# Cross-attention with layer norms, then a routed top-4 mixture of experts

A Trainium2 kernel in raw Bass, and a series of changes to it. Each change is traced through the code, then its result is given.

The attention part runs eight rows through a software pipeline: in step s the tensor engine scores row s, subtracts row maxima from rows s and s-1, projects row s-2 and ranks the expert choices of row s-3. Scores live in PSUM banks 0 to 3, and banks 4 to 7 hold transposes, projections and ranks that the scalar and vector engines copy out. The vector engine finds maxima and the top four experts, the scalar engine takes exponentials and copies, and GpSimd scatters token rows into `routed` by indirect DMA from a ring of `SLOTS` buffers. Afterwards tiles are loaded back into `xt`, run through the expert matmuls, stored and summed with their weights. Every hand-over between engines is a counted semaphore written by hand.

## The inputs

The reference program's inputs, by name, type and shape:

~~~text
x: float32 [8, 128, 128]
ctx_1024: float32 [8, 128, 128]
L0_xattn_wq: float32 [128, 128]
L0_xattn_bq: float32 [128]
L0_xattn_wk: float32 [128, 128]
L0_xattn_bk: float32 [128]
L0_xattn_wv: float32 [128, 128]
L0_xattn_bv: float32 [128]
L0_xattn_wo: float32 [128, 128]
L0_xattn_bo: float32 [128]
L0_ffn_norm_scale: float32 [128]
L0_ffn_gate_w: float32 [32, 128]
L0_ffn_gate_b: float32 [32]
L0_ffn_w1: float32 [32, 256, 128]
L0_ffn_b1: float32 [32, 256]
L0_ffn_w2: float32 [32, 128, 128]
L0_ffn_b2: float32 [32, 128]
~~~

## The kernel

This version passes the check below. Parts that the changes do not touch are left out, as marked.

~~~python
from contextlib import ExitStack
import numpy as np
import concourse.bass as bass
from concourse import mybir
F32 = mybir.dt.float32
BF16 = mybir.dt.bfloat16
I32 = mybir.dt.int32
U32 = mybir.dt.uint32
ALU = mybir.AluOpType
ACT = mybir.ActivationFunctionType
AX = mybir.AxisListType
P = 128
B = 8
D = 128
H = 16
DK = D // H
G = 4
HP = H // 2
E = 32
K = 4
FF = 128
TOK = B * P
C = 64
UNITS = 64
TILES = 48
PAIRS = TILES // 2
FIRST = E
SINGLES = E // 2
DOUBLE = UNITS - TILES
WB = 8
PE_ROWS = (1, 3, 5, 7)
U = 4
ITEMS = [(0,), (1,)] + [(2 * q, 2 * q + 1) for q in range(1, PAIRS)]
START = 3
BEFORE = [sum(map(len, ITEMS[:i])) for i in range(len(ITEMS) + 1)]
PARTS = ((0, 1), (1, 4), (4, 8))
ROW = D + 4
LIMIT = 7.0
ROUND = 3.0 * 2.0 ** 22
ALPHA = 1.702
EPS = 1e-5
C_ID, C_TRI, C_IOTA, C_BASE, C_CODE, C_P, C_DUMMY = 0, 128, 256, 288, 320, 352, 353
C_PAIR = C_DUMMY + TILES
C_NEXT, C_HALF, C_PART, C_MASK = C_PAIR + 1, C_PAIR + 2, C_PAIR + 3, C_PAIR + 4
C_BQ, C_BK, C_BV, C_END = C_MASK + 4, C_MASK + 8, C_MASK + 9, C_MASK + 11
C_BQF = C_MASK + 10
GH = H // G
SLOTS = 3
SUMMED = B - 3
def sent_back(i):
    return 16 * sum(len(ITEMS[j]) for j in range(i % U, i + 1, U))
def fetched(q):
    return 32 * (q // U + 1) - (16 if q % U == 0 else 0)
# ... lines 54 to 74 left out
def blank_rows():
    r = np.zeros((C, E, ROW), np.float32)
    r[:, :, D] = K * TOK + C * np.arange(E)[None, :] + np.arange(C)[:, None]
    return r
def build(nc, x, ctxT, wqkvT, woT, bo, scale, gateT, gate_b, w12T, b12, blank, consts, out):
    ctx = ExitStack()
    def sb(name, shape, dt=F32):
        return ctx.enter_context(nc.sbuf_tensor(name, shape, dt))
    def sem(name):
        return ctx.enter_context(nc.semaphore(name))
    with ctx:
        routed = nc.dram_tensor("routed", (E * TOK, ROW), F32, kind="Internal").ap()
        returned = nc.dram_tensor("returned", (K * TOK + C * E + TILES * P, D), F32, kind="Internal").ap()
# ... lines 88 to 138 left out
        rs2 = sb("rs2", [P, 1])
        xr = sb("xr", [P, B, D])
        st3 = sb("st3", [P, B, 6])
        mv3 = sb("mv3", [P, B, 2])
        ve3 = sb("ve3", [P, B])
        rs3 = sb("rs3", [P, B])
        a3 = sb("a3", [P, B])
        c3 = sb("c3", [P, B])
        tmp = sb("tmp", [P, D])
        rows = sb("rows", [P, SLOTS, K, ROW])
        tT = sb("tT", [P, P])
        top = sb("top", [P, B, 8])
        topi = sb("topi", [P, 8], U32)
        ew = sb("ew", [P, B, K])
        sw = sb("sw", [P, B])
        rsw = sb("rsw", [P, B])
        w_all = sb("w_all", [P, B, K])
        hot = sb("hot", [P, K, E])
        m_bf = sb("m_bf", [P, B - SUMMED, E], BF16)
        m_sum = sb("m_sum", [P, E], BF16)
        pl_hot = sb("pl_hot", [P, K, E])
        pos = sb("pos", [P, SLOTS, K], U32)
        cnt = sb("cnt", [UNITS, E])
        share = sb("share", [UNITS, E])
        whole = sb("whole", [UNITS, E])
        nt = sb("nt", [UNITS, E])
        ones_e = sb("ones_e", [UNITS, E])
        incl = sb("incl", [UNITS, E])
        excl = sb("excl", [UNITS, E])
        past = sb("past", [UNITS, E])
        plan = sb("plan", [UNITS, 4])
# ... lines 170 to 173 left out
        cnt_i = sb("cnt_i", [UNITS, 1])
        a_i = sb("a_i", [UNITS, 1])
        m_i = sb("m_i", [UNITS, 1])
        r0_i = sb("r0_i", [UNITS, 1])
        diag = sb("diag", [UNITS, 4, UNITS])
        tab = sb("tab", [1, 2, UNITS], I32)
        inv = sb("inv", [P, 3, TILES])
        aside = sb("aside", [P, TILES])
        xt = sb("xt", [P, TILES, ROW])
        xtT = sb("xtT", [P, 2, 2, P])
        glu = sb("glu", [P, 2, 2, FF])
        lin = sb("lin", [P, 2, 2, FF])
        sg = sb("sg", [P, 2, 2, FF])
        gs = sb("gs", [P, 2, 2, FF])
        hid = sb("hid", [P, 2, 2, FF])
        hidT = sb("hidT", [P, 2, 2, P])
        dest_all = sb("dest_all", [P, TILES], U32)
        fin = w12_sb[:, :, :].rearrange("p e c -> p (e c)")[:, 0:B * K * D].rearrange("p (b k d) -> p b k d", b=B, k=K)
        acc = y_all
        y_slots = [pT[:, i // 2, 1, 2 * (i % 2):2 * (i % 2) + 2, :] for i in range(U)]
        scores = [ctx.enter_context(nc.psum_tensor(f"scores{i}", [P, 1024], F32)) for i in range(2)]
        bank = [scores[0][:, 0:512], scores[0][:, 512:1024], scores[1][:, 0:512], scores[1][:, 512:1024]]
        bank += [ctx.enter_context(nc.psum_tensor(f"bank{i}", [P, 512], F32))[:, :] for i in range(4, 8)]
        mT_ps = [bank[4][:, 0:P], bank[6][:, 0:P]]
        v_ps = bank[7][:, 0:2 * D].rearrange("p (r d) -> p r d", r=2)
        onT_ps = bank[4][:, P:2 * P]
        wo_ps = bank[5][:, P:P + D]
        tT_ps = bank[5][:, 2 * P:3 * P]
        g_ps = bank[5][:, 3 * P:3 * P + E]
        rank_ps = bank[6][:, 2 * P:2 * P + E]
        bo_ps = bank[5][:, 0:P]
        tT_late = bank[1][:, 0:P]
        g_late = bank[0][:, 0:E]
        cst_ld = sem("cst_ld")
        qa_mm = sem("qa_mm")
# ... lines 209 to 319 left out
        def counts_of(e):
            return m_bf[:, max(e - SUMMED, 0), :]
        def table(engine, kind, row, start, count, top):
            _, vals = nc.values_load_multi_w_load_instructions(
                tab[0:1, row, bass.ds(start, count)], engines=(kind,), min_val=0, max_val=top,
                skip_runtime_bounds_check_because="the plan clamps the expert to E-1 and the row to the expert's")
            return list(vals)
        def load_starts(engine, j):
            starts = routed.rearrange("(e r) c -> r e c", e=E)[0:C]
            if j >= 2:
                engine.wait_ge(xs_ld[j % 2], 16 * (j // 2))
            engine.dma_start(xt[C:P, 4 * j:4 * j + 4, :], starts[:, 4 * j:4 * j + 4, :]).then_inc(xs_ld[j % 2], 16)
        def load_kept(engine, b):
            src = returned[0:K * TOK, :].rearrange("(b p k) d -> b p k d", k=K, p=P)
            engine.dma_start(fin[:, b, :, :], src[b]).then_inc(fin_ld[b], 16)
        def store_out(engine, b):
            engine.wait_ge(acc_done[b], K)
            engine.dma_start(out[b * P:(b + 1) * P, :], acc[:, b, :]).then_inc(out_st, 16)
        def weighted_sum(engine, bs):
            engine.wait_ge(w_done, 1)
            engine.wait_ge(xr_done, B)
            for k in range(K):
                for b in bs:
                    if k:
                        engine.wait_ge(acc_done[b], k)
                    else:
                        engine.wait_ge(fin_ld[b], 16)
                    engine.scalar_tensor_tensor(out=acc[:, b, :], in0=fin[:, b, k, :], scalar=w_all[:, b, k:k + 1],
                                                in1=acc[:, b, :] if k else xr[:, b, :],
                                                op0=ALU.mult, op1=ALU.add).then_inc(acc_done[b], 1)
        @block.sync
        def _(sp):
# ... lines 352 to 368 left out
            for i in range(SLOTS):
                sp.wait_ge(sent[i], 16 * K * len(range(i, B, SLOTS)))
            for q in range(PAIRS):
                d = q - SINGLES
# ... lines 373 to 384 left out
                for h in range(2):
                    landed = first_ld if q == 0 and h == 0 else xa_ld[q % U]
                    sp.dma_start(xt[0:C, 2 * q + h, :], routed[bass.ds(row_q[h], C), :]).then_inc(landed, 16)
                if q % 2 == 1 and 1 < q < SINGLES - 1:
                    load_starts(sp, (q + 1) // 2)
                if d >= 0:
                    if d >= 2:
                        sp.wait_ge(xb_ld[d % 2], 32 * (d // 2))
                    for h in range(2):
                        sp.dma_start(xt[C:P, 2 * q + h, :], routed[bass.ds(row_d[2 + h], C), :]).then_inc(xb_ld[d % 2], 16)
            for i in range(len(ITEMS) - U, len(ITEMS)):
                sp.wait_ge(back[i % U], sent_back(i))
# ... lines 397 to 402 left out
        def _(pool):
            pool.memset(half_neg[:, :], -0.5).then_inc(pool_set, 1)
            pool.memset(v_ext[:, :, :, :], 0.0).then_inc(pool_set, 1)
            pool.memset(mx[:, :, :], 0.0).then_inc(pool_set, 1)
            pool.memset(rows[:, :, :, D:ROW], 0.0).then_inc(pool_set, 1)
            pool.memset(bias_tab[:, :], 0.0).then_inc(btab_set, 1)
            pool.memset(aside[:, :], 0.0).then_inc(btab_set, 1)
            pool.wait_ge(pool_set, 4)
            pool.memset(v_ext[:, :, :, DK:DK + 1], 1.0).then_inc(pool_set, 1)
            def root_one(i):
                lo, hi = PARTS[i]
                pool.wait_ge(ve1_done, i + 1)
                pool.tensor_tensor(rs1[:, lo:hi], ve1[:, lo:hi], half_neg[:, 0:hi - lo], ALU.pow).then_inc(rs1_done, 1)
            def add_bo(lo, hi):
                pool.wait_ge(bo_done, 1)
                for b in range(lo, hi):
                    pool.tensor_tensor(xbo[:, b, :], x_sb[:, b, :], bo_full[:, :], ALU.add).then_inc(xbo_done, 1)
            root_one(0)
            root_one(1)
            pool.wait_ge(cst_ld, 16)
            pool.tensor_scalar(m_sum[:, :], cst[:, C_BASE:C_BASE + E], 1.0 / P, None, ALU.mult).then_inc(msum_done, 1)
            pool.tensor_scalar(less_base[:, :], cst[:, C_BASE:C_BASE + E], -1.0 / P, None, ALU.mult).then_inc(msum_done, 1)
            pool.tensor_scalar(oh_first[:, :], cst[:, C_IOTA:C_IOTA + E], cst[:, C_PART:C_PART + 1], None,
                               ALU.is_equal).then_inc(btab_set, 1)
            for i in range(3):
                pool.wait_ge(x_ld[i], 16)
            root_one(2)
            pool.wait_ge(s_mm[0], 2)
            pool.wait_ge(btab_part, 1)
            pool.tensor_tensor(b_res[:, 0, :], b_sb[0:2 * E, :], bias_tab[0:2 * E, :], ALU.subtract).then_inc(bres_done, 1)
            pool.wait_ge(s_mm[0], 3)
            add_bo(0, B // 2)
            pool.wait_ge(s_mm[1], 3)
            add_bo(B // 2, B)
            def split_again():
                pool.wait_ge(s_mm[0], 4)
                pool.wait_ge(btab_part, 2)
                pool.wait_ge(bres_done, 1)
                pool.tensor_tensor(b_res[0:E, 1, :], b_res[0:E, 0, :], bias_tab[0:E, :], ALU.subtract).then_inc(bres_done, 1)
            def scatter(r, ks):
                pool.wait_ge(rows_done, r + 1)
                pool.wait_ge(pos_done, r + 1)
                pool.wait_ge(filled, 16)
                pool.sem_inc(pool_turn, 1)
                for k in ks:
                    pool.indirect_dma_start(
                        out=routed, out_offset=bass.IndirectOffsetOnAxis(ap=pos[:, r % SLOTS, k:k + 1], axis=0),
                        in_=rows[:, r % SLOTS, k, :], in_offset=None).then_inc(sent[r % SLOTS], 16)
            def root(c):
                if c >= 1:
                    pool.wait_ge(rows_done, c)
                    pool.wait_ge(g_done, c)
                if c < B - 2:
                    pool.wait_ge(mv2_done, c + 1)
                    pool.tensor_scalar(ve2[:, :], mv2[:, 1:2], 1.0 + EPS, EPS * EPS, ALU.mult,
                                       ALU.add).then_inc(ve2_done, 1)
                pool.wait_ge(ve2_done, c + 1)
                pool.tensor_tensor(rs2[:, :], ve2[:, :], half_neg[:, 0:1], ALU.pow).then_inc(rs2_done, 1)
            def write_codes(r):
                if r >= SLOTS:
                    pool.wait_ge(sent[r % SLOTS], 16 * K * (r // SLOTS))
                pool.sem_inc(pool_turn, 1)
                pool.tensor_copy(rows[:, r % SLOTS, :, D], cst[:, C_CODE + K * r:C_CODE + K * (r + 1)]).then_inc(code_set, 1)
            def add_counts(r):
                pool.wait_ge(rank_mm, r + 1)
                pool.tensor_tensor(m_sum[:, :], m_sum[:, :], counts_of(r), ALU.add).then_inc(msum_done, 1)
                pool.wait_ge(code_set, r + 1)
            for s in range(B):
                c, e = s - 2, s - 3
# ... lines 472 to 482 left out
            root(B - 2)
            pool.wait_ge(code_set, B - 1)
            scatter(B - 3, (0, 1, 2))
            root(B - 1)
            write_codes(B - 1)
            scatter(B - 3, (3,))
            scatter(B - 2, range(K))
            pool.wait_ge(code_set, B)
            scatter(B - 1, range(K))
            pool.wait_ge(ve3_done, 1)
# ... lines 493 to 502 left out
        def _(act):
            act.dma_start(wqkv_sb[:, :], wqkvT).then_inc(wqkv_ld, 16)
            act.dma_start(cst[:, :], consts).then_inc(cst_ld, 16)
            ctx_rows = ctxT.rearrange("i (b t) -> i b t", b=B)
            act.dma_start(cT_all[:, 1:4, :], ctx_rows[:, 1:4]).then_inc(c_ld[1], 16)
            act.dma_start(bo_sb[:, :], bo.to_broadcast([P, D])).then_inc(ln_ld, 16)
            act.dma_start(sc_sb[:, :], scale.to_broadcast([P, D])).then_inc(ln_ld, 16)
            act.dma_start(gb_sb[:, :], gate_b.to_broadcast([P, E])).then_inc(ln_ld, 16)
            def copy(dst, src):
                return act.activation(dst, src, ACT.Copy)
            def by_row(src):
                return src.rearrange("p (b s) -> p b s", s=P)
            def take_y(i, src):
                lo, hi = PARTS[i]
                act.wait_ge(yT_mm, i + 1)
                copy(yT_all[:, lo:hi, :], by_row(src)).then_inc(yT_done, 1)
            def take_q(src):
                act.wait_ge(qa_mm, 1)
                for j in range(GH // 2):
                    act.activation(qm[:, 4:8, j, :], by_row(src), ACT.Identity, bias=cst[:, C_BQ + j:C_BQ + j + 1],
                                   scale=cst[:, C_MASK + j:C_MASK + j + 1]).then_inc(qa_done, 1)
            def take_k(i, src):
                lo, hi = PARTS[i]
                act.wait_ge(kT_mm, i + 1)
                act.activation(kT_sb[:, lo:hi, :], by_row(src), ACT.Identity,
                               bias=cst[:, C_BK:C_BK + 1]).then_inc(kT_done, 1)
            def take_v(r):
                act.wait_ge(v_mm, max(r + 1, 2))
                copy(v_ext[:, r % 2, :, 0:DK], v_ps[:, r % 2, :].rearrange("p (h d) -> p h d", h=H)).then_inc(v_done, 1)
            def round_bias(i):
                n = (3 - i) * E
                if i == 0:
                    act.wait_ge(bias_ld, 16)
                    act.wait_ge(btab_set, 1)
                else:
                    act.wait_ge(bres_done, i)
                src = b_res[0:n, i - 1, :] if i else b_sb[:, :]
                copy(bias_tab[0:n, :], src).then_inc(btab_part, 1)
            def exp_half(half, r):
                act.wait_ge(st_mm[half], r + 1)
                act.activation(pT[:, half, :, :, :], scores[half][:, :].rearrange("p (j i s) -> p j i s", j=2, i=HP // 2),
                               ACT.Exp, scale=float(DK) ** -0.5).then_inc(exp_done[half], 1)
# ... lines 545 to 547 left out
            def take_x2(c):
                act.wait_ge(tmp_done, c + 1)
                copy(x2[:, c, :], wo_ps).then_inc(x2_done, 1)
            def write_rows(c):
                if c >= SLOTS:
                    act.wait_ge(sent[c % SLOTS], 16 * K * (c // SLOTS))
                act.wait_ge(rs2_done, c + 1)
                act.activation(rows[:, c % SLOTS, :, 0:D], tmp[:, None, :].to_broadcast([P, K, D]), ACT.Copy,
                               scale=rs2[:, 0:1]).then_inc(rows_done, 1)
            def take_on(c):
                act.wait_ge(onT_mm, c + 1)
                copy(onT[:, :], onT_ps).then_inc(onT_done, 1)
            def take_o(b):
                act.wait_ge(pv_mm, b + 1)
                copy(oT[:, :, :], bank[7]).then_inc(oT_done, 1)
            def take_t(c, src):
                act.wait_ge(tT_mm, c + 1)
                copy(tT[:, :], src).then_inc(tT_done, 1)
# ... lines 566 to 622 left out
            def take_rows(i):
                act.wait_ge(xtT_mm, i + 1)
                n = len(ITEMS[i])
                copy(xtT[:, i % 2, 0:n, :], bank[4 + i % 2][:, 0:n * P].rearrange("p (h s) -> p h s", h=n)).then_inc(xtT_done, 1)
# ... lines 627 to 647 left out
            def fetch(u):
                if u % 4 == 0:
                    second.extend(table(act, mybir.EngineType.Activation, 0, TILES + u, 4, E - 1))
                act.dma_start(wb[:, u // 2, u % 2, :], w12T[:, bass.ds(second[u], 1), :]).then_inc(wb_ld[u // 4], 16)
            def spread_weights(j):
                if j == 0:
                    act.wait_ge(w_done, 1)
                for m in (2 * j, 2 * j + 1):
                    r, k = m // K, m % K
                    act.activation(diag_w[:, r, k, :], ident, ACT.Copy,
                                   scale=w_all[:, PE_ROWS[r], k:k + 1]).then_inc(diag_w_done, 1)
# ... lines 659 to 677 left out
        def _(pe):
            def busy(k, b=7):
                for _ in range(k):
                    pe.matmul(bank[b], ones_bf[:, :], ones_bf[:, None, :].to_broadcast([P, 4, P]), start=True, stop=True)
            pe.wait_ge(const_set, 1)
            busy(9)
            def turn_y(i, dst):
                lo, hi = PARTS[i]
                pe.wait_ge(y_done, hi)
                for b in range(lo, hi):
                    ins = pe.transpose(dst[:, (b - lo) * P:(b - lo + 1) * P], y_all[:, b, :], ident)
                ins.then_inc(yT_mm, 1)
            def project_k(i, dst):
                lo, hi = PARTS[i]
                pe.wait_ge(c_ld[i], 16)
                pe.matmul(dst, wqkv_sb[:, D:2 * D], cT_all[:, lo:hi, :], start=True, stop=True).then_inc(kT_mm, 1)
            def project_q(i, dst):
                lo, hi = PARTS[i]
                pe.wait_ge(yT_done, i + 1)
                return pe.matmul(dst, wqkv_sb[:, 0:D], yT_all[:, lo:hi, :], start=True, stop=True)
            def project_v(r):
                pe.matmul(v_ps[:, r % 2, :], cT_all[:, r, :], wqkv_sb[:, 2 * D:3 * D], start=True, stop=True).then_inc(v_mm, 1)
            def group(g):
                return slice(32 * g, 32 * g + 32)
            def plain(g, r, j):
                return pe.matmul(bank[g][:, j * P:(j + 1) * P], qm[group(g), r, j, :], kT_sb[group(g), r, :],
                                 start=True, stop=True)
            def shift(g, j):
                pe.matmul(bank[g][:, j * P:(j + 1) * P], sel[group(g), j, :], mT_sb[group(g), :], start=True, stop=False)
            def shifted(g, r, j):
                return pe.matmul(bank[g][:, j * P:(j + 1) * P], kT_sb[group(g), r, :], qm[group(g), r, j, :],
                                 start=False, stop=True)
            def scores_block(half, row_plain, row_shifted):
                mine, other = (2 * half, 2 * half + 1), (2 - 2 * half, 3 - 2 * half)
                last = None
                for i in range(2 * GH):
                    if row_plain is not None and i < GH:
                        for g in mine:
                            last = plain(g, row_plain, i)
                        if i == GH - 1:
                            last.then_inc(s_mm[half], 1)
                    if row_shifted is not None:
                        for g in other:
                            if i % 2 == 0:
                                shift(g, i // 2)
                            else:
                                last = shifted(g, row_shifted, i // 2)
                        if i == 2 * GH - 1:
                            last.then_inc(st_mm[1 - half], 1)
            def weigh_values(half, par):
                for g in range(2):
                    for j in range(GH):
                        ins = pe.matmul(bank[7][32 * j:32 * j + 32, (2 * half + g) * P:(2 * half + g + 1) * P],
                                        v_ext[:, par, GH * (2 * half + g) + j, :], pT[:, half, g, j, :], start=True, stop=True)
                return ins
            def turn_max(half, r):
                pe.wait_ge(split_done[half], r + 1)
                if r == 0:
                    pe.matmul(mT_ps[half][64 * half:64 * half + 64, :], mx[:, 2 * half:2 * half + 2, :], id_bf[:, :],
                              start=True, stop=True).then_inc(mT_mm[half], 1)
                else:
                    pe.matmul(mT_ps[half], mx[:, :, :], id_bf[:, :], start=True, stop=True).then_inc(mT_mm[half], 1)
            def turn_on(c):
                pe.wait_ge(on_done, c + 1)
                pe.transpose(onT_ps, on[:, :], ident).then_inc(onT_mm, 1)
            def project_o(c):
                pe.wait_ge(xbo_done, c + 1)
                pe.matmul(wo_ps, ident, xbo[:, c, :], start=True, stop=False)
                pe.wait_ge(onT_done, c + 1)
                pe.matmul(wo_ps, onT[:, :], wo_sb[:, :], start=False, stop=True).then_inc(wo_mm, 1)
            def rank(e):
                pe.wait_ge(m_done, e + 1)
                pe.wait_ge(msum_done, min(e, SUMMED) + 2)
                pe.matmul(rank_ps, tri_bf[:, :], counts_of(e), start=True, stop=False)
                for late in range(SUMMED, e):
                    pe.matmul(rank_ps, ones_bf[:, :], counts_of(late), start=False, stop=False)
                pe.matmul(rank_ps, ones_bf[:, :], m_sum[:, :], start=False, stop=True).then_inc(rank_mm, 1)
            def turn_o(b):
                pe.wait_ge(oT_done, b + 1)
                for g in range(G):
                    ins = pe.transpose(bank[4][:, g * P:(g + 1) * P], oT[:, g, :], ident)
                ins.then_inc(o_mm, 1)
            def turn_t(c, dst):
                pe.wait_ge(tmp_done, c + 1)
                pe.transpose(dst, tmp[:, :], ident).then_inc(tT_mm, 1)
            def gate(c, dst):
                pe.wait_ge(tT_done, c + 1)
                pe.matmul(dst, tT[:, :], gate_sb[:, :], start=True, stop=True).then_inc(gate_mm, 1)
            pe.wait_ge(wqkv_ld, 16)
            project_k(0, bank[4][:, 0:P])
            pe.wait_ge(cst_ld, 16)
            turn_y(0, bank[0])
            busy(1)
            project_q(0, bank[2][:, 0:P]).then_inc(qb_mm, 1)
            busy(2)
            for s in range(B):
# ... lines 774 to 776 left out
                    pe.wait_ge(qb_done, 1)
                if s == 1:
                    pe.wait_ge(kT_done, 2)
                    pe.wait_ge(qb_done, 4)
                if s == 4:
                    pe.wait_ge(qa_done, 2)
                    pe.wait_ge(qb_done, 8)
                if b >= 0:
                    pe.wait_ge(exp_done[0], b + 1)
                    pe.wait_ge(mT_done[1], b + 1)
                scores_block(0, a, b if b >= 0 else None)
                if s == 0:
                    scores_block(1, 0, None)
                    turn_y(1, bank[5])
                    project_k(1, bank[6][:, P:4 * P])
                    project_v(0)
                    project_v(1)
                    pe.wait_ge(const_set, 4)
                    turn_max(0, 0)
                    project_q(1, bank[5][:, 0:3 * P]).then_inc(qb_mm, 1)
                if s == 1:
                    pe.wait_ge(const_set, 5)
                    pe.wait_ge(wo_ld, 32)
                    pe.matmul(bo_ps, cst[:, C_BV:C_BV + 1].to_broadcast([P, P]), wo_sb[:, :],
                              start=True, stop=True).then_inc(bo_mm, 1)
                    pe.wait_ge(kT_done, 3)
                if b >= 0:
                    if b >= 1:
                        pe.wait_ge(oT_done, b)
                    pe.wait_ge(v_done, b + 2 if b + 2 < B else B)
                    weigh_values(0, b % 2)
                if c >= 0:
                    if c >= 1:
                        pe.wait_ge(g_done, c)
                        project_o(c)
                if c == 0:
                    pe.wait_ge(onT_done, 1)
                if s >= 1:
                    turn_max(0, a)
                if b >= 0:
                    pe.wait_ge(exp_done[1], b + 1)
                    weigh_values(1, b % 2).then_inc(pv_mm, 1)
                if e >= 0:
                    rank(e)
                pe.wait_ge(mT_done[0], a + 1)
                scores_block(1, a if s else None, a)
                if s == 0:
# ... lines 824 to 827 left out
                else:
# ... lines 829 to 842 left out
                        pe.wait_ge(plhot_done, e + 1)
                    turn_max(1, a)
                    if s == 1:
                        project_q(2, bank[5]).then_inc(qa_mm, 1)
                    if c == 0:
                        pe.wait_ge(x2_done, 1)
                        turn_t(c, tT_ps)
                    if c >= 0:
                        gate(c, g_ps)
                    turn_on(b)
            pe.wait_ge(exp_done[0], B)
            pe.wait_ge(mT_done[1], B)
            scores_block(0, None, B - 1)
            pe.wait_ge(onT_done, B - 1)
            rank(B - 3)
            pe.wait_ge(g_done, B - 2)
            project_o(B - 2)
            pe.wait_ge(oT_done, B - 1)
            weigh_values(0, (B - 1) % 2)
            pe.wait_ge(exp_done[1], B)
            weigh_values(1, (B - 1) % 2).then_inc(pv_mm, 1)
            turn_t(B - 2, tT_late)
# ... lines 865 to 883 left out
            for late in range(SUMMED, B):
                pe.matmul(bank[7][0:UNITS, 0:E], ones_bf[:, 0:UNITS], counts_of(late), start=False, stop=False)
            pe.matmul(bank[7][0:UNITS, 0:E], ones_bf[:, 0:UNITS], less_base[:, :], start=False, stop=True).then_inc(cnt_mm, 1)
            pe.wait_ge(plan_step, 2)
            busy(9)
            pe.wait_ge(diag_done, 1)
            pe.wait_ge(plhot_done, B)
            pe.matmul(bank[6][:, 0:4 * UNITS], ones_f[0:UNITS, :], diag[:, :, :], start=True, stop=True).then_inc(plan_mm, 1)
            def turn_rows(i):
                q = ITEMS[i][0] // 2
# ... lines 894 to 901 left out
                for h, t in enumerate(ITEMS[i]):
                    ins = pe.transpose(bank[4 + i % 2][:, h * P:(h + 1) * P], xt[:, t, 0:D], ident)
                ins.then_inc(xtT_mm, 1)
            def bias(dst, t, cols):
                q, h = t // 2, t % 2
                u = TILES + 2 * (q - SINGLES) + h
                hot_b = oh_unit[:, u:u + 1] if q >= SINGLES else oh_first[:, t:t + 1]
                pe.matmul(dst[0:C, :], oh_unit[:, t:t + 1].to_broadcast([P, C]), bias_tab[:, cols], start=True, stop=False)
                pe.matmul(dst[C:P, :], hot_b.to_broadcast([P, C]), bias_tab[:, cols], start=True, stop=False)
            def product(dst, t, src, cols):
                q, h = t // 2, t % 2
                w_b = wb[:, q - SINGLES, h, cols] if q >= SINGLES else w12_sb[:, t, cols]
                pe.matmul(dst[0:C, :], src[:, 0:C], w12_sb[:, bass.ds(first_of[t], 1), cols], start=False, stop=True)
                return pe.matmul(dst[C:P, :], src[:, C:P], w_b, start=False, stop=True)
            def pstep(i):
# ... lines 917 to 935 left out
                if i >= 1:
# ... lines 937 to 945 left out
                    for h in range(len(ITEMS[i - 1])):
                        pe.transpose(bank[6 + h][:, 0:P], hid[:, 1 - par, h, :], ident).then_inc(hidT_mm, 1)
                    if START <= i < len(ITEMS) - 1:
                        pe.wait_ge(xtT_done, i)
                        turn_rows(i + 1)
                    for h, t in enumerate(ITEMS[i - 1]):
# ... lines 952 to 954 left out
                        ins = product(sums[h], t, hidT[:, 1 - par, h, :], slice(2 * FF, 2 * FF + D))
                    ins.then_inc(y_mm, 1)
            pe.wait_ge(ffw_ld, 16 * B)
            pe.wait_ge(btab_set, 3)
# ... lines 959 to 964 left out
            for i in range(SLOTS):
                pe.wait_ge(sent[i], 16 * K * len(range(i, B, SLOTS)))
            busy(12)
            turn_rows(0)
# ... lines 969 to 979 left out
            for i, b in enumerate(PE_ROWS):
                pe.wait_ge(fin_ld[b], 16)
                for k in range(K):
                    ins = pe.matmul(bank[i][:, 0:D], diag_w[:, i, k, :], fin[:, b, k, :], start=False, stop=k == K - 1)
                ins.then_inc(weighed_mm, 1)
        @block.vector
        def _(dve):
            dve.memset(ones_bf[:, :], 1.0).then_inc(const_set, 1)
            dve.memset(ones_f[:, :], 1.0).then_inc(const_set, 1)
            def stats(lo, hi):
                for b in range(lo, hi):
                    dve.bn_stats(st1[:, b, :], x_sb[:, b, :]).then_inc(st1_done, 1)
            def variance(lo, hi):
                for b in range(lo, hi):
                    dve.wait_ge(st1_done, b + 1)
                    dve.bn_aggr(mv1[:, b, :], st1[:, b, :]).then_inc(mv1_done, 1)
                dve.wait_ge(mv1_done, hi)
                dve.tensor_scalar(ve1[:, lo:hi], mv1[:, lo:hi, 1], EPS, None, ALU.add).then_inc(ve1_done, 1)
            def normalise(i):
                dve.wait_ge(rs1_done, i + 1)
                for b in range(*PARTS[i]):
                    dve.tensor_scalar(y_all[:, b, :], x_sb[:, b, :], mv1[:, b, 0:1], rs1[:, b:b + 1],
                                      ALU.subtract, ALU.mult).then_inc(y_done, 1)
            def take_q(r, src, js):
                shape = [P, js.stop - js.start, P]
                dve.scalar_tensor_tensor(out=qm[:, r, js, :], in0=src[:, None, :].to_broadcast(shape),
                                         scalar=cst[:, C_BQF:C_BQF + 1],
                                         in1=cst[:, C_MASK + js.start:C_MASK + js.stop, None].to_broadcast(shape),
                                         op0=ALU.add, op1=ALU.mult).then_inc(qb_done, 1)
            dve.wait_ge(x_ld[0], 16)
            stats(0, 1)
            variance(0, 1)
            normalise(0)
            dve.wait_ge(x_ld[1], 16)
            stats(1, 4)
            variance(1, 4)
            dve.wait_ge(cst_ld, 16)
            dve.wait_ge(qb_mm, 1)
            take_q(0, bank[2][:, 0:P], slice(0, GH))
            normalise(1)
            dve.tensor_copy(id_bf[:, :], ident).then_inc(const_set, 1)
            dve.tensor_scalar(sel[:, :, :], cst[:, C_IOTA:C_IOTA + GH, None].to_broadcast([P, GH, P]),
                              cst[:, C_PAIR:C_PAIR + 1], -1.0, ALU.is_equal, ALU.mult).then_inc(const_set, 1)
            def row_max(half, r):
                mine = slice(2 * half, 2 * half + 2)
                dve.wait_ge(s_mm[half], r + 1)
                if r >= 1:
                    dve.wait_ge(mT_mm[half], r)
                dve.tensor_reduce(mx_words[:, mine, 0:GH], scores[half][:, :].rearrange("p (g j t) -> p g j t", g=2, j=GH),
                                  AX.X, ALU.max).then_inc(max_done[half], 1)
                dve.wait_ge(max_done[half], r + 1)
                dve.tensor_tensor(mx_parts[:, mine, 0:GH, 0], mx_words[:, mine, 0:GH], mx_parts[:, mine, 0:GH, 1],
                                  ALU.subtract).then_inc(split_done[half], 1)
            def row_counts(e):
                dve.wait_ge(hot_done, e + 1)
                if e <= SUMMED:
                    dve.wait_ge(msum_done, e + 2)
                with nc.allow_low_precision(reason="sums of at most four zeros and ones are exact"):
                    dve.tensor_reduce(counts_of(e), hot[:, :, :].rearrange("p k e -> p e k"), AX.X,
                                      ALU.add).then_inc(m_done, 1)
            def row_stats(c):
                dve.wait_ge(wo_mm, c + 1)
                dve.bn_stats(st2[:, :], wo_ps).then_inc(st2_done, 1)
                dve.wait_ge(st2_done, c + 1)
                if c >= 1:
                    dve.wait_ge(ve2_done, c)
                dve.bn_aggr(mv2[:, :], st2[:, :]).then_inc(mv2_done, 1)
                if c >= B - 2:
                    dve.wait_ge(mv2_done, c + 1)
                    dve.wait_ge(rs2_done, c)
                    dve.tensor_scalar(ve2[:, :], mv2[:, 1:2], 1.0 + EPS, EPS * EPS, ALU.mult, ALU.add).then_inc(ve2_done, 1)
            def row_scaled(c):
                dve.wait_ge(mv2_done, c + 1)
                if c >= 1:
                    dve.wait_ge(tT_mm, c)
                    dve.wait_ge(rows_done, c)
                dve.scalar_tensor_tensor(out=tmp[:, :], in0=wo_ps, scalar=mv2[:, 0:1],
                                         in1=sc_sb[:, :], op0=ALU.subtract, op1=ALU.mult).then_inc(tmp_done, 1)
            def row_places(e):
                dve.wait_ge(rank_mm, e + 1)
                dve.tensor_tensor(pl_hot[:, :, :], hot[:, :, :], rank_ps[:, None, :].to_broadcast([P, K, E]),
                                  ALU.mult).then_inc(plhot_done, 1)
                dve.wait_ge(plhot_done, e + 1)
                if e >= SLOTS:
                    dve.wait_ge(sent[e % SLOTS], 16 * K * (e // SLOTS))
                with nc.allow_low_precision(reason="row numbers below 2**15 are exact"):
                    dve.tensor_reduce(pos[:, e % SLOTS, :], pl_hot[:, :, :], AX.X, ALU.add).then_inc(pos_done, 1)
            def row_values(b):
                o16 = bank[4].rearrange("p (h d) -> p h d", h=H)
                dve.wait_ge(o_mm, b + 1)
                dve.reciprocal(rden[:, :, :], o16[:, :, DK:DK + 1]).then_inc(rden_done, 1)
                dve.wait_ge(rden_done, b + 1)
                if b >= 1:
                    dve.wait_ge(onT_mm, b)
                dve.tensor_tensor(on[:, :].rearrange("p (h d) -> p h d", h=H), o16[:, :, 0:DK],
                                  rden[:, :, :].to_broadcast([P, H, DK]), ALU.mult).then_inc(on_done, 1)
            def row_choice(c, src):
                dve.wait_ge(gate_mm, c + 1)
                dve.wait_ge(rs2_done, c + 1)
                dve.scalar_tensor_tensor(out=g_sb[:, :], in0=src, scalar=rs2[:, 0:1], in1=gb_sb[:, :],
                                         op0=ALU.mult, op1=ALU.add).then_inc(g_done, 1)
                dve.wait_ge(g_done, c + 1)
                dve.sem_inc(dve_turn, 1)
                dve.max(top[:, c, :], g_sb[:, :]).then_inc(top_done, 1)
                dve.wait_ge(top_done, c + 1)
                dve.max_index(topi[:, :], top[:, c, :], g_sb[:, :]).then_inc(topi_done, 1)
                dve.wait_ge(topi_done, c + 1)
                dve.tensor_tensor(hot[:, :, :], cst[:, None, C_IOTA:C_IOTA + E].to_broadcast([P, K, E]),
                                  topi[:, 0:K, None].to_broadcast([P, K, E]), ALU.is_equal).then_inc(hot_done, 1)
            dve.wait_ge(pool_set, 4)
            for s in range(B):
                a, b, c, e = s, s - 1, s - 2, s - 3
                row_max(0, a)
                if s == 1:
                    dve.wait_ge(bo_mm, 1)
                    dve.wait_ge(ln_ld, 48)
                    dve.tensor_tensor(bo_full[:, :], bo_ps, bo_sb[:, :], ALU.add).then_inc(bo_done, 1)
                    normalise(2)
                if s == 2:
                    dve.wait_ge(qa_done, 2)
                    for r in range(4, 8):
                        take_q(r, bank[5][:, (r - 4) * P:(r - 3) * P], slice(GH // 2, GH))
                if e >= 0:
# ... lines 1103 to 1112 left out
                if s == 0:
                    dve.wait_ge(qb_mm, 2)
                    for r in range(1, 4):
                        take_q(r, bank[5][:, (r - 1) * P:r * P], slice(0, GH))
                    dve.wait_ge(x_ld[2], 16)
                    stats(4, 8)
                    variance(4, 8)
                    dve.tensor_copy(tri_bf[:, :], cst[:, C_TRI:C_TRI + P]).then_inc(const_set, 1)
                    dve.memset(ones_e[:, :], 1.0).then_inc(const_set, 1)
                if b >= 0:
                    row_values(b)
# ... lines 1124 to 1148 left out
            dve.wait_ge(plan_step, 4)
            dve.tensor_tensor_scan(incl[:, :], ones_e[:, :], nt[:, :], 0.0, ALU.mult, ALU.add).then_inc(plan_step, 1)
            dve.wait_ge(plan_step, 5)
            dve.tensor_tensor(excl[:, :], incl[:, :], nt[:, :], ALU.subtract).then_inc(plan_step, 1)
            dve.tensor_scalar(past[:, :], incl[:, :], cst[0:UNITS, C_P:C_P + 1], None, ALU.is_le).then_inc(plan_step, 1)
            dve.wait_ge(plan_step, 7)
            dve.tensor_reduce(ecol[:, :], past[:, :], AX.X, ALU.add).then_inc(plan_step, 1)
# ... lines 1156 to 1158 left out
            dve.tensor_scalar(e_hot[:, :], cst[0:UNITS, C_IOTA:C_IOTA + E], plan[:, 0:1], None,
                              ALU.is_equal).then_inc(plan_step, 1)
            dve.wait_ge(plan_step, 10)
            dve.tensor_tensor_reduce(out=junk[:, 0, :], in0=e_hot[:, :], in1=excl[:, :], scale=1.0, scalar=0.0,
                                     op0=ALU.mult, op1=ALU.add, accum_out=base_i[:, :]).then_inc(plan_step, 1)
            dve.tensor_tensor_reduce(out=junk[:, 1, :], in0=e_hot[:, :], in1=cnt[:, :], scale=1.0, scalar=0.0,
                                     op0=ALU.mult, op1=ALU.add, accum_out=cnt_i[:, :]).then_inc(plan_step, 1)
            dve.wait_ge(plan_step, 12)
            dve.tensor_scalar(a_i[:, :], base_i[:, :], cst[0:UNITS, C_NEXT:C_NEXT + 1], -float(C), ALU.subtract,
# ... lines 1168 to 1237 left out
            def residual(b):
                if b == 0:
                    dve.wait_ge(rs3_done, 1)
                    dve.tensor_scalar(a3[:, :], rs3[:, :], 1.0, None, ALU.add).then_inc(a3_done, 1)
                    dve.tensor_tensor(c3[:, :], mv3[:, :, 0], rs3[:, :], ALU.mult).then_inc(a3_done, 1)
                    dve.wait_ge(a3_done, 2)
                dve.tensor_scalar(xr[:, b, :], x2[:, b, :], a3[:, b:b + 1], c3[:, b:b + 1],
                                  ALU.mult, ALU.subtract).then_inc(xr_done, 1)
# ... lines 1246 to 1252 left out
def kernel(x, ctx_1024, L0_xattn_wq, L0_xattn_bq, L0_xattn_wk, L0_xattn_bk, L0_xattn_wv, L0_xattn_bv,
# ... lines 1254 to 1260 left out
    arrays = {
# ... lines 1262 to 1269 left out
        "b12": np.tile(np.concatenate([b1, b2], axis=1), (3, 1)),
# ... lines 1271 to 1275 left out
    args = {k: nc.dram_tensor(f"in_{k}", v.shape, mybir.dt.from_np(v.dtype), kind="ExternalInput").ap()
            for k, v in arrays.items()}
    out = nc.dram_tensor("out_0", (TOK, D), F32, kind="ExternalOutput").ap()
# ... lines 1279 to 1282 left out
~~~

## The check

Each version is built for the chip and then run in the instruction-level simulator with its race detector on. The run must end, and the outputs must be finite and agree with the reference within bounds. A version can fail by a data race (a PSUM bank conflict among them), a semaphore race, a deadlock, NaN or inf, wrong values, a read of memory that it has not written, or a refusal by the build. The simulator fills memory that was never written with NaN and refuses most reads of bytes that still belong to an earlier tile.

## Change 1, to the kernel above

~~~diff
--- before.py
+++ after.py
@@ -702,28 +702,27 @@
             def plain(g, r, j):
                 return pe.matmul(bank[g][:, j * P:(j + 1) * P], qm[group(g), r, j, :], kT_sb[group(g), r, :],
                                  start=True, stop=True)
+            def products(g, r):
+                pe.matmul(bank[g], kT_sb[group(g), r, :], qm[group(g), r, :, :], start=True, stop=False)
             def shift(g, j):
-                pe.matmul(bank[g][:, j * P:(j + 1) * P], sel[group(g), j, :], mT_sb[group(g), :], start=True, stop=False)
-            def shifted(g, r, j):
-                return pe.matmul(bank[g][:, j * P:(j + 1) * P], kT_sb[group(g), r, :], qm[group(g), r, j, :],
-                                 start=False, stop=True)
+                return pe.matmul(bank[g][:, j * P:(j + 1) * P], sel[group(g), j, :], mT_sb[group(g), :],
+                                 start=False, stop=j == GH - 1)
             def scores_block(half, row_plain, row_shifted):
                 mine, other = (2 * half, 2 * half + 1), (2 - 2 * half, 3 - 2 * half)
-                last = None
-                for i in range(2 * GH):
-                    if row_plain is not None and i < GH:
+                if row_shifted is not None:
+                    for g in other:
+                        products(g, row_shifted)
+                if row_plain is not None:
+                    for j in range(GH):
                         for g in mine:
-                            last = plain(g, row_plain, i)
-                        if i == GH - 1:
-                            last.then_inc(s_mm[half], 1)
-                    if row_shifted is not None:
+                            last = plain(g, row_plain, j)
+                    last.then_inc(s_mm[half], 1)
+                if row_shifted is not None:
+                    pe.wait_ge(mT_done[1 - half], row_shifted + 1)
+                    for j in range(GH):
                         for g in other:
-                            if i % 2 == 0:
-                                shift(g, i // 2)
-                            else:
-                                last = shifted(g, row_shifted, i // 2)
-                        if i == 2 * GH - 1:
-                            last.then_inc(st_mm[1 - half], 1)
+                            last = shift(g, j)
+                    last.then_inc(st_mm[1 - half], 1)
             def weigh_values(half, par):
                 for g in range(2):
                     for j in range(GH):
@@ -783,7 +782,6 @@
                     pe.wait_ge(qb_done, 8)
                 if b >= 0:
                     pe.wait_ge(exp_done[0], b + 1)
-                    pe.wait_ge(mT_done[1], b + 1)
                 scores_block(0, a, b if b >= 0 else None)
                 if s == 0:
                     scores_block(1, 0, None)
~~~

The change issues one full-bank product per group first, adds the shifts onto it afterwards, and moves the `mT_done` wait inside `scores_block`. Two things are to be checked: whether `row_max` has finished reading a bank before `products` overwrites it without the earlier `mT_done[1]` wait, and whether each `shift` with `start=False` adds to the columns that `products` wrote.

`turn_max(1, b)` waits for `split_done[1]` of b+1. That count comes from the second instruction of `row_max(1, b)`, which itself waits on `max_done[1]`, raised by the `tensor_reduce` that reads `scores[1]`. The transpose stands in step b, ahead of `products` into banks 2 and 3 in step b+1. This covers row 0 too: the removed wait at step 1 could be met only with that transpose already queued. Banks 0 and 1 have `turn_max(0, a)` ahead of them in the same way. The moved `mT_done` wait still precedes every `shift`, the only reader of `mT_sb` in the block.

`products` writes 4 x 128 = 512 fp32 columns, one whole 2 KiB bank, with `start=True`. The Trainium skill, page "PSUM — Partial Sum Buffer", states that such a matmul sets the written-bits of its columns and that a later one without the flag adds there. The `plain` matmuls between them use the banks in `mine`, never those in `other`. Each of the four shifts therefore adds once to its own 128 columns, and `st_mm` rises with the last.

Verdict: it passes the check.

Result: the version passed the check.

## Change 2, to the kernel above

~~~diff
--- before.py
+++ after.py
@@ -196,7 +196,7 @@
         bank += [ctx.enter_context(nc.psum_tensor(f"bank{i}", [P, 512], F32))[:, :] for i in range(4, 8)]
         mT_ps = [bank[4][:, 0:P], bank[6][:, 0:P]]
         v_ps = bank[7][:, 0:2 * D].rearrange("p (r d) -> p r d", r=2)
-        onT_ps = bank[4][:, P:2 * P]
+        onT_ps = bank[6][:, P:2 * P]
         wo_ps = bank[5][:, P:P + D]
         tT_ps = bank[5][:, 2 * P:3 * P]
         g_ps = bank[5][:, 3 * P:3 * P + E]
~~~

The change moves `onT_ps` from `bank[4]` to the same columns of `bank[6]`, which also holds `mT_ps[1]` and `rank_ps`. Two things are to be checked: whether the read of `mT_ps[1]` after `turn_max(1, a)` ends before `turn_on(b)` writes that bank, and whether `take_on` has read `onT_ps` before the tensor engine next writes `bank[6]`.

In step 1, a is 1 and b is 0. `turn_max(1, 1)` writes all 128 partitions of `bank[6][:, 0:P]` and raises `mT_mm[1]` to 2; the maxima are then copied out into `mT_sb`, counted by `mT_done[1]`. The tensor queue goes on with `project_q(2, bank[5])`, which waits for `yT_done` of 3 from `take_y`, and with `turn_on(0)`, which waits for `on_done` of 1 from `row_values` on the vector engine. Neither semaphore is raised by the copy, and nothing printed makes either of them wait for it. The wait for `mT_done[1]` of 2 stands in step 2, behind `turn_on(0)`.

So the transpose may write `bank[6]` columns 128 to 255 while the copy still reads columns 0 to 127. The Trainium skill, page "PSUM — Partial Sum Buffer", says two engines on one bank and quadrant collide whichever bytes they touch.

The other place holds. In step 2 the queue waits for `onT_done` of 1 before `turn_max(0, a)`, and in steps 3 to 7 it waits inside `project_o(c)`, each time ahead of `rank(e)` and `turn_max(1, a)`; after the loop it waits for `onT_done` of B - 1 ahead of `rank(B - 3)`, and inside `project_o(B - 1)` ahead of `rank(B - 2)`. The unordered pair is the read of `mT_ps[1]` against `turn_on(0)`.

Verdict: it fails with a data race.

Result: the version failed with a data race.

~~~text
PsumBankConflict: PSUM bank conflict (core 0): PE WRITE(bank6) and the earlier Activation READ(bank6) both use PSUM bank 6, partitions 64-95, and nothing orders them: the earlier instruction is Activation instruction #23 and engine PE is only synchronized with Activation instructions through #22. Two engines may not access one 2048-byte PSUM bank within the same 32-partition quadrant at the same time, reads included and whether or not their bytes overlap (here partitions 64-127 on Activation and 0-127 on PE): the bank is one single-ported RAM per partition and the hardware does not arbitrate. On trn2 the NEFF runs to completion and NRT reports TRAINIUM_NC_ERROR_TYPE_PSUM_COLLISION (NRT_EXEC_COMPLETED_WITH_ERR, code 1004), a colliding read can return corrupted data and a colliding Activation or DVE write is mostly dropped; measured for every pairing of a PE write, an Activation read or write and a DVE read or write in one block, clean across quadrants and across banks. Order the two with a semaphore wait, or put them on different banks. (neuron-cc's scheduler fences such pairs, in a pass concourse does not run; Tile serializes the accesses to each PSUM bank.)
[cut]
~~~

## Change 3, to the kernel above

~~~diff
--- before.py
+++ after.py
@@ -709,21 +709,34 @@
                                  start=False, stop=True)
             def scores_block(half, row_plain, row_shifted):
                 mine, other = (2 * half, 2 * half + 1), (2 - 2 * half, 3 - 2 * half)
-                last = None
-                for i in range(2 * GH):
-                    if row_plain is not None and i < GH:
-                        for g in mine:
-                            last = plain(g, row_plain, i)
-                        if i == GH - 1:
-                            last.then_inc(s_mm[half], 1)
+                def shifts(j):
                     if row_shifted is not None:
                         for g in other:
-                            if i % 2 == 0:
-                                shift(g, i // 2)
-                            else:
-                                last = shifted(g, row_shifted, i // 2)
-                        if i == 2 * GH - 1:
-                            last.then_inc(st_mm[1 - half], 1)
+                            shift(g, j)
+                def products(j):
+                    if row_shifted is not None:
+                        for g in other:
+                            ins = shifted(g, row_shifted, j)
+                        if j == GH - 1:
+                            ins.then_inc(st_mm[1 - half], 1)
+                def plains(j):
+                    if row_plain is not None:
+                        for g in mine:
+                            ins = plain(g, row_plain, j)
+                        if j == GH - 1:
+                            ins.then_inc(s_mm[half], 1)
+                shifts(0)
+                products(0)
+                shifts(1)
+                plains(0)
+                plains(1)
+                products(1)
+                plains(2)
+                shifts(2)
+                plains(3)
+                products(2)
+                shifts(3)
+                products(3)
             def weigh_values(half, par):
                 for g in range(2):
                     for j in range(GH):
@@ -809,8 +822,6 @@
                     if c >= 1:
                         pe.wait_ge(g_done, c)
                         project_o(c)
-                if c == 0:
-                    pe.wait_ge(onT_done, 1)
                 if s >= 1:
                     turn_max(0, a)
                 if b >= 0:
@@ -1010,16 +1021,15 @@
             stats(0, 1)
             variance(0, 1)
             normalise(0)
+            dve.wait_ge(cst_ld, 16)
+            dve.tensor_copy(id_bf[:, :], ident).then_inc(const_set, 1)
+            dve.tensor_scalar(sel[:, :, :], cst[:, C_IOTA:C_IOTA + GH, None].to_broadcast([P, GH, P]),
+                              cst[:, C_PAIR:C_PAIR + 1], -1.0, ALU.is_equal, ALU.mult).then_inc(const_set, 1)
+            dve.wait_ge(qb_mm, 1)
+            take_q(0, bank[2][:, 0:P], slice(0, GH))
             dve.wait_ge(x_ld[1], 16)
             stats(1, 4)
             variance(1, 4)
-            dve.wait_ge(cst_ld, 16)
-            dve.wait_ge(qb_mm, 1)
-            take_q(0, bank[2][:, 0:P], slice(0, GH))
-            normalise(1)
-            dve.tensor_copy(id_bf[:, :], ident).then_inc(const_set, 1)
-            dve.tensor_scalar(sel[:, :, :], cst[:, C_IOTA:C_IOTA + GH, None].to_broadcast([P, GH, P]),
-                              cst[:, C_PAIR:C_PAIR + 1], -1.0, ALU.is_equal, ALU.mult).then_inc(const_set, 1)
             def row_max(half, r):
                 mine = slice(2 * half, 2 * half + 2)
                 dve.wait_ge(s_mm[half], r + 1)
@@ -1090,6 +1100,8 @@
             for s in range(B):
                 a, b, c, e = s, s - 1, s - 2, s - 3
                 row_max(0, a)
+                if s == 0:
+                    normalise(1)
                 if s == 1:
                     dve.wait_ge(bo_mm, 1)
                     dve.wait_ge(ln_ld, 48)
~~~

The change reorders the matmuls in `scores_block`, moves `normalise(1)` and the constant setup on the vector engine, and drops the `onT_done` wait at `c == 0`. Two things are to be checked: whether `take_on(0)` has read `onT_ps` before `turn_max(0, a)` writes `bank[4]`, and whether each `shifted` follows its `shift` with no other `start=True` in that bank between them.

`turn_on(0)` ends step 1 with a write of `bank[4][:, P:2 * P]`; `take_on(0)` reads it on the scalar engine and raises `onT_done` to 1. In step 2, a is 2, b is 1 and c is 0. The tensor queue waits for `exp_done[0]` of 2, `mT_done[1]` of 2, `oT_done` of 1 and `v_done` of 3. With c equal to 0 it skips `project_o(c)`, whose `pe.wait_ge(onT_done, c + 1)` protects the later rows. `turn_max(0, 2)` then waits for `split_done[0]` of 3, a vector count, and writes 128 partitions of `bank[4][:, 0:P]`.

None of these counts is raised by `take_on(0)`, and no printed line places what raises them behind it, so its read of columns 128 to 255 may still run during the write of columns 0 to 127. The columns differ, but bank and quadrants are the same, and PSUM does not arbitrate between two engines there.

The matmul order itself holds: on the banks in `other` the calls run shifts(0), products(0) up to shifts(3), products(3), and every `plain` goes to `mine`. The missing order is on `bank[4]` at c equal to 0.

Verdict: it fails with a data race.

Result: the version failed with a data race.

~~~text
PsumBankConflict: PSUM bank conflict (core 0): PE WRITE(bank4) and the earlier Activation READ(bank4) both use PSUM bank 4, partitions 0-31, and nothing orders them: the earlier instruction is Activation instruction #27 and engine PE is only synchronized with Activation instructions through #24. Two engines may not access one 2048-byte PSUM bank within the same 32-partition quadrant at the same time, reads included and whether or not their bytes overlap (here partitions 0-127 on Activation and 0-127 on PE): the bank is one single-ported RAM per partition and the hardware does not arbitrate. On trn2 the NEFF runs to completion and NRT reports TRAINIUM_NC_ERROR_TYPE_PSUM_COLLISION (NRT_EXEC_COMPLETED_WITH_ERR, code 1004), a colliding read can return corrupted data and a colliding Activation or DVE write is mostly dropped; measured for every pairing of a PE write, an Activation read or write and a DVE read or write in one block, clean across quadrants and across banks. Order the two with a semaphore wait, or put them on different banks. (neuron-cc's scheduler fences such pairs, in a pass concourse does not run; Tile serializes the accesses to each PSUM bank.)
[cut]
~~~
